# A change to a kernel

A Trainium2 kernel in raw Bass. Each change is traced through the code before it is run; then its result is given, and at the end why.

## The inputs

The reference program's inputs, by name, type and shape:

~~~text
L0_attn_x: float32 [4, 2048, 256]
L0_attn_sin: float32 [1369, 16]
L0_attn_cos: float32 [1369, 16]
L0_attn_w_qkv: float32 [256, 768]
L0_attn_b_qkv: float32 [768]
L0_attn_w_proj: float32 [256, 256]
L0_attn_b_proj: float32 [256]
L0_ffn_w_gate: float32 [704, 256]
L0_ffn_w_up: float32 [704, 256]
L0_ffn_w_down: float32 [256, 704]
~~~

## The kernel

This version passes the check below. Parts that the changes do not touch are left out, as marked.

~~~python
from contextlib import ExitStack
import concourse.bass as bass
from concourse import mybir
F32 = mybir.dt.float32
BF16 = mybir.dt.bfloat16
I32 = mybir.dt.int32
ALU = mybir.AluOpType
ACT = mybir.ActivationFunctionType
AX = mybir.AxisListType
P = 128
B, N, C = 4, 2048, 256
H, DH = 16, 16
HALF = DH // 2
G = B * H
ROPE = 1369
PRE = N - ROPE
FF = 704
FH = FF // 2
BLK = 16
CT = C // P
CHUNK = 512
CHUNKS = N // CHUNK
NCH = B * CHUNKS
KT = N // P
TILES = B * KT
SCALE = 0.25
EPS = 1e-5
PARTS = 3
STACK = 6 * DH
ROWS = STACK + PARTS
UNROLL = 4
FK = [(0, 128), (128, 128), (256, FH - 256)]
BELOW = 1.0 + 2.0 ** -22
ROUND = 1.5 * 2.0 ** 22
EXPONENT = 0x7F800000
TILES_S = KT * CHUNKS
S_BANKS, T_BANKS, O_BANK = 4, 3, 7
AHEAD = 4
RING = []
for _i in range(TILES_S):
    RING.append(("s", _i, 0))
    if _i == AHEAD - 1:
        RING.append(("m", CHUNKS - 1, -1))
    elif _i % 16 == AHEAD - 1:
        RING.append(("m", _i // 16 - 1, 0))
VAR_STEPS = 6
LN_STEPS = 6
class Turn:
    def __init__(self, eng, i):
        self.eng, self.i, self.products = eng, i, {}
    def __mul__(self, k):
        if k not in self.products:
            self.products[k] = self.eng.snap(self.i * k)
        return self.products[k]
class At:
    def __init__(self, i, c):
        self.i, self.c, self.u = i, c, c % UNROLL
    def times(self, k, plus=0):
        return self.i * (UNROLL * k) + (self.c * k + plus)
    def back(self, steps):
        return At(self.i, self.c - steps)
    def static(self, c):
        return isinstance(self.i, int) and self.c == c
    def quad(self, k, plus=0):
        return self.i * k + (self.c // UNROLL * k + plus)
def wait_after(eng, sem, value):
    if not isinstance(value, int) or value > 0:
        eng.wait_ge(sem, value)
def run_steps(eng, total, stages):
    longest = max(lag for lag, _ in stages)
    first = -(-(longest + UNROLL) // UNROLL) * UNROLL
    last = total // UNROLL * UNROLL
    def straight(s):
        for lag, fn in stages:
            if 0 <= s - lag < total:
                fn(At(0, s - lag))
    if last - first < UNROLL:
        first = last = total + longest
    for s in range(first):
        straight(s)
    if last > first:
        with eng.Fori(0, (last - first) // UNROLL) as register:
            i = Turn(eng, register)
            for u in range(UNROLL):
                for lag, fn in stages:
                    fn(At(i, first + u - lag))
        for s in range(last, total + longest):
            straight(s)
def ring_place(kind, i):
    return next(q for q, (k, j, _) in enumerate(RING) if (k, j) == (kind, i))
def t_bank(i):
    return S_BANKS + (i % T_BANKS if i < TILES_S - 1 else 1)
def before_in_bank(i):
    d = 1
    while t_bank((i - d) % TILES_S) != t_bank(i):
        d += 1
    return d
def each_head(eng, first, fn):
    turns = (G - first) // UNROLL
    for g in range(first):
        fn(At(0, g))
    with eng.Fori(0, turns) as register:
        i = Turn(eng, register)
        for j in range(UNROLL):
            fn(At(i, first + j))
    for g in range(first + turns * UNROLL, G):
        fn(At(0, g))
def layer_kernel(nc, x, xT, sinT, cosT, w_qk, w_v, b_qk, b_v, w_proj, b_proj, w_gate, w_up, w_down, eye, out):
    nc.disable_value_cache = True
    ctx = ExitStack()
    with ctx:
        def sb(name, shape, dt=F32):
            return ctx.enter_context(nc.sbuf_tensor(name, shape, dt))
        def sem(name):
            return ctx.enter_context(nc.semaphore(name))
        qk_dram = nc.dram_tensor("qk_parts", (B, 4, PARTS, 2, 8, HALF, N), BF16, kind="Internal").ap()
        qk_heads = qk_dram.rearrange("b (m k) j s h d t -> (b m) k j s h d t", k=2)
        att_dram = nc.dram_tensor("att", (G, DH + 1, N), F32, kind="Internal").ap()
        inv_dram = nc.dram_tensor("inverse_sums", (G, N), F32, kind="Internal").ap()
        ps = ctx.enter_context(nc.psum_tensor("ps", [P, 8, 512], F32))
        ident = sb("ident", [P, P])
        ident16 = sb("ident16", [P, P], BF16)
        v_all = sb("v_all", [P, B * H * KT * DH])
        wgT = sb("wgT", [P, CT, FF])
        wuT = sb("wuT", [P, CT, FF])
        wdT = sb("wdT", [P, 6, C])
        wp = sb("wp", [P, CT, C])
        bp_bc = sb("bp_bc", [P, C])
        ones = sb("ones", [P, 4])
# ... lines 130 to 132 left out
        def carve():
            at = [0]
            def take(words, pattern=None, dt=F32, **dims):
                a = arena[:, at[0]:at[0] + words]
                at[0] += words
                assert at[0] <= arena_words
                if dt != F32:
                    a = a.bitcast(dt)
                return a.rearrange(pattern, **dims) if pattern else a
            return take
        take = carve()
        q_f = [take(4 * CHUNK, "p (m t) -> p m t", m=4) for _ in range(2)]
# ... lines 145 to 148 left out
        sin_t = take(N)
        xt = [take(CT * CHUNK, "p (c t) -> p c t", c=CT) for _ in range(2)]
        wqk = take(CT * 2 * C, "p (c n) -> p c n", c=CT)
        wv = take(CT * C, "p (c n) -> p c n", c=CT)
        bqk = take(4)
        bv_bc = take(C)
        WB = (6 * C + 6 * C + 2 * FF) // BLK
# ... lines 156 to 170 left out
        sum_t = [take(KT) for _ in range(4)]
        at_r = [take(CT * P, "p (c t) -> p c t", c=CT) for _ in range(4)]
        sm_r = [take(CT * P, "p (c t) -> p c t", c=CT) for _ in range(4)]
        xr_r = [take(C) for _ in range(4)]
        y_r = [take(C) for _ in range(4)]
        x1_r = [take(C) for _ in range(4)]
        xh_r = [take(C) for _ in range(4)]
        xm_r = [take(C) for _ in range(2)]
        xhT_r = [take(C, "p (c t) -> p c t", c=CT) for _ in range(2)]
        y2_r = [take(C) for _ in range(4)]
        o_r = [take(C) for _ in range(4)]
        hT_r = [take(6 * P, "p (k t) -> p k t", k=6) for _ in range(2)]
        bn1, bn2 = (take(24, "p (t s) -> p t s", s=6) for _ in range(2))
        std1, std2, rstd1, rstd2, shift1, shift2, ln_t, ln_d = (take(4) for _ in range(8))
        sum1, sum2, var1, var2 = (take(4) for _ in range(4))
        x_am, x_sc, x_inv = ([take(C // BLK) for _ in range(2)] for _ in range(3))
        h_am, h_sc, h_inv = ([take(FF // BLK) for _ in range(2)] for _ in range(3))
        hh_r = [v_all[:, i * FF:(i + 1) * FF] for i in range(4)]
# ... lines 189 to 207 left out
        att_n, xb_done, proj_psum, y_done, y_step = (sem(n) for n in (
            "att_n", "xb_done", "proj_psum", "y_done", "y_step"))
        std1_done, ln1_step, x1_done = sem("std1_done"), sem("ln1_step"), sem("x1_done")
        xq_step, xr_step, xh_done, xhT_psum, xhT_out = (sem(n) for n in ("xq_step", "xr_step", "xh_done", "xhT_psum", "xhT_out"))
        gu_psum, e_done, h_done = (sem(n) for n in ("gu_psum", "e_done", "h_done"))
        hq_step, hr_step, hq_done, hT_psum, hT_out, dn_psum = (sem(n) for n in (
            "hq_step", "hr_step", "hq_done", "hT_psum", "hT_out", "dn_psum"))
        var1_step, var2_step = sem("var1_step"), sem("var2_step")
        y2_done, y2_step, std2_done, ln2_step, o_done = (sem(n) for n in ("y2_done", "y2_step", "std2_done", "ln2_step", "o_done"))
# ... lines 217 to 219 left out
        LEFT = FF - 5 * P
        block = ctx.enter_context(nc.Block())
        @block.sync
        def _(sp):
# ... lines 224 to 226 left out
            sp.dma_start(wd_n, w_down.rearrange("(r p) f -> p r f", p=P)).then_inc(wffn_in, 16)
            sp.dma_start(ident[:, :], eye).then_inc(ident_in, 16)
            sp.dma_start(wqk, w_qk.rearrange("(c p) n -> p c n", p=P)).then_inc(wa_in, 16)
            sp.dma_start(wv, w_v.rearrange("(c p) n -> p c n", p=P)).then_inc(wa_in, 16)
# ... lines 231 to 239 left out
            def load_x(n):
                wait_after(sp, v_psum, n.times(2, -2))
                sp.dma_start(xt[n.u % 2], xT.rearrange("(c p) t -> p c t", p=P)[:, :, bass.ds(n.times(CHUNK), CHUNK)]
                             ).then_inc(xt_in[n.u % 2], 16)
            def store_parts(n):
                sp.wait_ge(parts_ready, n.times(1, 1))
                for j in range(PARTS):
                    dst = qk_dram[n.quad(1)].rearrange("m j s h d t -> j (s h d) m t")
                    sp.dma_start(dst[j, :, :, n.u * CHUNK:(n.u + 1) * CHUNK], part[n.u % 2][:, j]
                                 ).then_inc(parts_out[n.u % 2], 16)
            run_steps(sp, NCH, [(0, load_x), (3, store_parts)])
            for p in range(2):
                sp.wait_ge(parts_out[p], 16 * PARTS * NCH // 2)
            def load_stack(bm, h8):
                slot = h8 % 4
                for i, j in enumerate((0, 0, 0, 1, 1, 2)):
                    sp.dma_start(qs[slot][DH * i:DH * i + DH, :], qk_heads[bm, 0, j, :, h8]).then_inc(slot_in[slot], 16)
                for i, n in ((0, 3), (3, 2), (5, 1)):
                    sp.dma_start(ks[slot][DH * i:DH * i + DH * n, :], qk_heads[bm, 1, 0:n, :, h8]
                                 ).then_inc(slot_in[slot], 16)
# ... lines 260 to 292 left out
            def load_tile(b, q, c):
                if not isinstance(q, int):
                    sp.wait_ge(y_done, b * KT + q * 4 + (c - 3))
                for ct in range(CT):
                    heads, tokens = slice(ct * 8, ct * 8 + 8), bass.ds(q * (4 * P) + c * P, P)
                    sp.dma_start(at_r[c][:, ct], att_v[b, heads, 0:DH, tokens]).then_inc(c_in[c], 16)
                    sp.dma_start(sm_r[c][:, ct], inv_v[b, heads, tokens].unsqueeze(1).broadcast_to([8, DH, P])
                                 ).then_inc(c_in[c], 16)
                sp.dma_start(xr_r[c], x[bass.ds(b * N + q * (4 * P) + c * P, P), :]).then_inc(c_in[c], 16)
# ... lines 302 to 312 left out
            with sp.Fori(1, B) as b:
                with sp.Fori(0, KT // 4) as q:
                    for c in range(4):
                        load_tile(b, q, c)
        @block.tensor
        def _(pe):
            pe.wait_ge(ident_in, 16)
            pe.wait_ge(w_quant, 2)
            n = 0
            for nat in (wg_n, wu_n):
                for ct in range(CT):
                    for r0, nr in ((0, 4), (4, 2)):
                        wait_after(pe, wt_out, n - 3)
                        for r in range(r0, r0 + nr):
                            rows = min(P, FF - r * P)
                            mm = nc.tensor.transpose(ps[:, n % 4, (r - r0) * P:(r - r0) * P + rows],
                                                     nat[0:rows, r, ct * P:ct * P + P], ident[0:rows, 0:rows])
                        mm.then_inc(wt_psum, 1)
                        n += 1
            for hf in range(2):
                for r in range(CT):
                    wait_after(pe, wt_out, n - 3)
                    for j, (f0, nf) in enumerate(FK):
                        mm = nc.tensor.transpose(ps[0:nf, n % 4, j * P:j * P + P],
                                                 wd_n[:, r, hf * FH + f0:hf * FH + f0 + nf], ident[:, :])
                    mm.then_inc(wt_psum, 1)
                    n += 1
            pe.wait_ge(wt_out, 12)
            pe.wait_ge(wa_in, 64)
            def project(n):
                p = n.u % 2
                pe.wait_ge(xt_in[p], n.quad(32, 16 * (n.u // 2 + 1)))
                for m in range(4):
                    wait_after(pe, qk_out, n.times(4, m - 3))
                    for c in range(CT):
                        mm = nc.tensor.matmul(ps[:, m, :], wqk[:, c, m * P:(m + 1) * P], xt[p][:, c],
                                              start=(c == 0), stop=(c == CT - 1))
                    mm.then_inc(qk_psum, 1)
                for v in range(2):
                    wait_after(pe, v_out, n.times(2, v - 1))
                    for t in range(2):
                        for c in range(CT):
                            mm = nc.tensor.matmul(ps[:, 4 + v, t * C:(t + 1) * C],
                                                  xt[p][:, c, (2 * v + t) * P:(2 * v + t + 1) * P], wv[:, c],
                                                  start=(c == 0), stop=(c == CT - 1))
                    mm.then_inc(v_psum, 1)
            run_steps(pe, NCH, [(0, project)])
            pe.wait_ge(b_const, 2)
            pe.wait_ge(prep, 5)
            pe.wait_ge(qk_out, 4 * NCH)
            pe.wait_ge(v_out, 2 * NCH)
            def ring_free(g, q):
                back = q - S_BANKS
                if g.static(0) and back >= 0 and RING[back][2] < 0:
                    back -= S_BANKS
                if g.static(G):
                    back -= S_BANKS
                if g.static(0) and back < 0:
                    return
                kind, i, head_off = RING[back]
                h = g.back((1 if back < 0 else 0) - head_off)
                if kind == "s":
                    pe.wait_ge(s_done, h.times(TILES_S, i + 1))
                else:
                    pe.wait_ge(mt_out, h.times(CHUNKS, i + 1))
            def s_tile(g, i):
                if i == 0:
                    pe.wait_ge(slot_in[g.u], g.quad(144, 144))
                q = ring_place("s", i)
                ring_free(g, q)
                qt, kc = i // CHUNKS, i % CHUNKS
                nc.tensor.matmul(ps[:, q % S_BANKS, :], qs[g.u][0:STACK, qt * P:(qt + 1) * P],
                                 ks[g.u][0:STACK, kc * CHUNK:(kc + 1) * CHUNK],
                                 start=True, stop=True).then_inc(s_psum, 1)
            def m_tile(g, r):
                pe.wait_ge(m_split, g.times(CHUNKS, r + 1))
                q = ring_place("m", r)
                ring_free(g.back(RING[q][2]), q)
                bank = ps[96:99, q % S_BANKS, :].bitcast(BF16)
                for t in range(4):
                    mm = nc.tensor.transpose(bank[:, t * P:(t + 1) * P], mp[g.u % 2][:, 4 * r + t, 0:PARTS], ident16[:, :])
                mm.then_inc(mt_psum, 1)
            def t_tile(g, kb, qb):
                i = kb * CHUNKS + qb
                if kb == 0:
                    pe.wait_ge(mt_out, g.times(CHUNKS, qb + 1))
                wait_after(pe, p_ready, g.times(TILES_S, i - before_in_bank(i) + 1))
                nc.tensor.matmul(ps[:, t_bank(i), :], ks[g.u][0:ROWS, kb * P:(kb + 1) * P],
                                 qs[g.u][0:ROWS, qb * CHUNK:(qb + 1) * CHUNK],
                                 start=True, stop=True).then_inc(t_psum, 1)
            def pv(g, kb):
                if kb == 0:
                    pe.wait_ge(v_staged, g.times(1, 1))
                    wait_after(pe, o_out, g.times(1))
                pe.wait_ge(p_ready, g.times(TILES_S, CHUNKS * (kb + 1)))
                for qb in range(CHUNKS):
                    mm = nc.tensor.matmul(ps[32 * qb:32 * qb + 32, O_BANK, :], vs[g.u % 2][:, kb, :],
                                          pt[kb % 2][:, qb * CHUNK:(qb + 1) * CHUNK],
                                          start=(kb == 0), stop=(kb == KT - 1))
                mm.then_inc(pv_step, 1)
            def head(g):
                nxt, after = g.back(-1), g.back(-2)
                for kb in range(KT):
                    for qb in range(CHUNKS):
                        t_tile(g, kb, qb)
                        i = kb * CHUNKS + qb + AHEAD
                        if i < TILES_S and not g.static(G - 1):
                            s_tile(nxt, i)
                        elif i >= TILES_S and not g.static(G - 1) and not g.static(G - 2):
                            s_tile(after, i - TILES_S)
                    if kb % 4 == 3 and not g.static(G - 1):
                        m_tile(nxt, kb // 4)
                    if kb:
                        pv(g, kb - 1)
                    elif not g.static(0):
                        pv(g.back(1), KT - 1)
            for kind, i, head_off in RING:
                if kind == "s":
                    s_tile(At(0, 0), i)
                elif not head_off:
                    m_tile(At(0, 0), i)
            for i in range(AHEAD):
                s_tile(At(0, 1), i)
            m_tile(At(0, 0), CHUNKS - 1)
            each_head(pe, 1, head)
            pv(At(0, G - 1), KT - 1)
            pe.wait_ge(wp_in, 32)
            pe.wait_ge(o_out, G)
            pe.wait_ge(s_done, G * TILES_S)
            def proj(n):
                pe.wait_ge(att_n, n.times(1, 1))
                wait_after(pe, y_done, n.times(1))
                for ct in range(CT):
                    mm = nc.tensor.matmul(ps[:, 0, 0:C], at_r[n.u][:, ct], wp[:, ct], start=(ct == 0), stop=(ct == CT - 1))
                mm.then_inc(proj_psum, 1)
            def xT_tile(n):
                pe.wait_ge(xh_done, n.times(1, 1))
                wait_after(pe, hT_out, n.times(2, -4))
                for ct in range(CT):
                    mm = nc.tensor.transpose(ps[:, 1, ct * P:(ct + 1) * P], xh_r[n.u][:, ct * P:(ct + 1) * P], ident[:, :])
                mm.then_inc(xhT_psum, 1)
            def gate_up(n):
                pe.wait_ge(xhT_out, n.times(1, 1))
                for hf in range(2):
                    wait_after(pe, h_done, n.times(2, hf - 1))
                    for ct in range(CT):
                        for w, bank in ((wgT, 2 + 2 * hf), (wuT, 3 + 2 * hf)):
                            mm = nc.tensor.matmul(ps[:, bank, 0:FH], xhT_r[n.u % 2][:, ct], w[:, ct, hf * FH:(hf + 1) * FH],
                                                  start=(ct == 0), stop=(ct == CT - 1))
                    mm.then_inc(gu_psum, 1)
            def hT_tile(n):
                for hf, bank in enumerate((6, 1)):
                    pe.wait_ge(hq_done, n.times(2, hf + 1))
                    wait_after(pe, hT_out, n.times(2, hf - 1))
                    if hf and not (isinstance(n.i, int) and n.c + 2 >= TILES):
                        pe.wait_ge(xhT_out, n.times(1, 3))
                    for j, (f0, nf) in enumerate(FK):
                        mm = nc.tensor.transpose(ps[0:nf, bank, j * P:(j + 1) * P],
                                                 hh_r[n.u][:, hf * FH + f0:hf * FH + f0 + nf], ident[:, :])
                    mm.then_inc(hT_psum, 1)
            def down(n):
                wait_after(pe, y2_done, n.times(1))
                pe.wait_ge(hT_out, n.times(2, 2))
                for k in range(6):
                    nf = FK[k % 3][1]
                    mm = nc.tensor.matmul(ps[:, 7, 0:C], hT_r[n.u % 2][0:nf, k], wdT[0:nf, k],
                                          start=(k == 0), stop=(k == 5))
                mm.then_inc(dn_psum, 1)
            run_steps(pe, TILES, [(7, xT_tile), (2, proj), (9, hT_tile), (7, gate_up), (9, down)])
        @block.scalar
        def _(act):
            n = 0
            for wT in (wgT, wuT):
                for ct in range(CT):
                    for c0, c1 in ((0, 4 * P), (4 * P, FF)):
                        act.wait_ge(wt_psum, n + 1)
                        nc.scalar.activation(wT[:, ct, c0:c1], ps[:, n % 4, 0:c1 - c0], ACT.Copy).then_inc(wt_out, 1)
                        n += 1
            for hf in range(2):
                for r in range(CT):
                    act.wait_ge(wt_psum, n + 1)
                    nc.scalar.activation(wdT[:, 3 * hf:3 * hf + 2, r * P:(r + 1) * P],
                                         ps[:, n % 4, 0:2 * P].rearrange("p (j t) -> p j t", j=2), ACT.Copy)
                    nf = FK[2][1]
                    nc.scalar.activation(wdT[0:nf, 3 * hf + 2, r * P:(r + 1) * P], ps[0:nf, n % 4, 2 * P:3 * P],
                                         ACT.Copy).then_inc(wt_out, 1)
                    n += 1
            act.wait_ge(wa_in, 64)
            act.wait_ge(prep, 4)
            act.wait_ge(wt_out, 12)
            def qk_out_of_psum(n):
                p = n.u % 2
                wait_after(act, t1_done, n.times(1, -1))
                for m in range(4):
                    act.wait_ge(qk_psum, n.times(4, m + 1))
                    nc.scalar.activation(q_f[p][:, m], ps[:, m, :], ACT.Identity, bias=bqk[:, m:m + 1],
                                         scale=1.0 if m % 2 else SCALE).then_inc(qk_out, 1)
                act.wait_ge(qk_out, n.times(4, 4))
                wait_after(act, qr_done, n.times(1, -1))
                for a, b in ((0, 64), (64, 0)):
                    nc.scalar.activation(rot[p][a:a + 64], q_f[p][b:b + 64], ACT.Copy).then_inc(rot_ready, 1)
            run_steps(act, NCH, [(0, qk_out_of_psum)])
            act.sem_inc(o_store[0], 16 * CHUNKS)
            act.sem_inc(o_store[1], 16 * CHUNKS)
            def maxima(g, r):
                bank = ring_place("m", r) % S_BANKS
                act.wait_ge(mt_psum, g.times(CHUNKS, r + 1))
                nc.scalar.activation(qs[g.u][96:99, r * CHUNK:(r + 1) * CHUNK],
                                     ps[96:99, bank, :].bitcast(BF16)[:, 0:CHUNK], ACT.Copy).then_inc(mt_out, 1)
            def out_of_psum(g):
                act.wait_ge(pv_step, g.times(KT, KT))
                act.wait_ge(o_store[g.u % 2], g.quad(32 * CHUNKS, 16 * CHUNKS * (g.u // 2 + 1)))
                nc.scalar.activation(ost[g.u % 2], ps[:, O_BANK, :], ACT.Copy).then_inc(o_out, 1)
            def head(g):
                for kb in range(KT):
                    wait_after(act, pv_step, g.times(KT, kb - 1))
                    for qb in range(CHUNKS):
                        i = kb * CHUNKS + qb
                        act.wait_ge(t_psum, g.times(TILES_S, i + 1))
                        nc.scalar.activation(pt[kb % 2][:, qb * CHUNK:(qb + 1) * CHUNK],
                                             ps[:, t_bank(i), :], ACT.Exp).then_inc(p_ready, 1)
                        if not g.static(0) and kb == 1 and qb == 0:
                            out_of_psum(g.back(1))
                    if kb % 4 == 3 and not g.static(G - 1):
                        maxima(g.back(-1), kb // 4)
            for r in range(CHUNKS):
                maxima(At(0, 0), r)
            each_head(act, 1, head)
            out_of_psum(At(0, G - 1))
            def norm1(n):
                act.wait_ge(ln1_step, n.quad(LN_STEPS, LN_STEPS))
                wait_after(act, y2_done, n.times(1, -3))
                nc.scalar.activation(x1_r[n.u], y_r[n.u], ACT.Identity, bias=shift1[:, n.u:n.u + 1],
                                     scale=rstd1[:, n.u:n.u + 1]).then_inc(x1_done, 1)
            def norm2(n):
                act.wait_ge(ln2_step, n.quad(LN_STEPS, LN_STEPS))
                wait_after(act, out_st[n.u], n.quad(16))
                nc.scalar.activation(o_r[n.u], y2_r[n.u], ACT.Identity, bias=shift2[:, n.u:n.u + 1],
                                     scale=rstd2[:, n.u:n.u + 1]).then_inc(o_done, 1)
            def store_out(n):
                act.wait_ge(o_done, n.times(1, 1))
                act.dma_start(out[bass.ds(n.times(P), P), :], o_r[n.u]).then_inc(out_st[n.u], 16)
            def xT_out(n):
                act.wait_ge(xhT_psum, n.times(1, 1))
                wait_after(act, gu_psum, n.times(2, -2))
                nc.scalar.activation(xhT_r[n.u % 2], ps[:, 1, 0:C].rearrange("p (c t) -> p c t", c=CT),
                                     ACT.Copy).then_inc(xhT_out, 1)
            def hT_out_of_psum(n):
                wait_after(act, dn_psum, n.times(1, -1))
                for hf, bank in enumerate((6, 1)):
                    act.wait_ge(hT_psum, n.times(2, hf + 1))
                    nf = FK[2][1]
                    nc.scalar.activation(hT_r[n.u % 2][:, 3 * hf:3 * hf + 2], ps[:, bank, 0:2 * P]
                                         .rearrange("p (k t) -> p k t", k=2), ACT.Copy)
                    nc.scalar.activation(hT_r[n.u % 2][0:nf, 3 * hf + 2], ps[0:nf, bank, 2 * P:3 * P],
                                         ACT.Copy).then_inc(hT_out, 1)
            def silu(n):
                wait_after(act, h_done, n.times(2, -2))
                for hf in range(2):
                    act.wait_ge(gu_psum, n.times(2, hf + 1))
                    nc.scalar.activation(e_r[n.u % 2][:, hf * FH:(hf + 1) * FH], ps[:, 2 + 2 * hf, 0:FH], ACT.Silu
                                         ).then_inc(e_done, 1)
            def std(n, step, var, sd, done):
                if n.u == 3:
                    act.wait_ge(step, n.quad(VAR_STEPS, VAR_STEPS))
                    nc.scalar.activation(sd, var, ACT.Sqrt).then_inc(done, 1)
            run_steps(act, TILES, [
                (14, norm2), (6, norm1), (7, xT_out), (9, hT_out_of_psum), (7, silu),
                (2, lambda n: std(n, var1_step, var1, std1, std1_done)),
                (10, lambda n: std(n, var2_step, var2, std2, std2_done)), (14, store_out)])
            for c in range(4):
                act.wait_ge(out_st[c], 16 * TILES // 4)
        @block.vector
        def _(dve):
            def quantise(jobs):
                def v(a):
                    return a.rearrange("p (b e) -> p b e", e=BLK)
                def bc(a, blocks):
                    return a.unsqueeze(2).broadcast_to([P, blocks, BLK])
                for k in range(1, 9):
                    for x, xn, m, am, sc, inv, step, at, blocks in jobs:
                        if k > 1:
                            dve.wait_ge(step, at({3: 1, 4: 2}.get(k, k - 1)))
                        if k == 1:
                            ins = nc.vector.tensor_reduce(am, v(x), AX.X, ALU.max, apply_absolute_value=True)
                        elif k == 2:
                            ins = nc.vector.tensor_scalar(inv, am, BELOW / 6.0, 1e-12 * BELOW, ALU.mult, ALU.max)
                        elif k == 3:
                            ins = nc.vector.tensor_scalar(sc, am, 1.0 / 6.0, 1e-12, ALU.mult, ALU.max)
                        elif k == 4:
                            ins = nc.vector.reciprocal(inv, inv)
                        elif k == 5:
                            ins = nc.vector.tensor_tensor(v(xn), v(x), bc(inv, blocks), ALU.mult)
                        elif k == 6:
                            ins = nc.vector.tensor_scalar(m.bitcast(I32), xn.bitcast(I32), EXPONENT, None, ALU.bitwise_and)
                        elif k == 7:
                            ins = nc.vector.tensor_scalar(m, m, 1.0, ROUND, ALU.max, ALU.mult)
                        else:
                            ins = nc.vector.tensor_tensor(xn, xn, m, ALU.add)
                        ins.then_inc(step, 1)
            dve.wait_ge(w_pad, 1)
            dve.wait_ge(wffn_in, 80)
            quantise([(w_nat, w_xn, w_m, w_am, w_sc, w_inv, w_step, lambda k: k, WB)])
            dve.wait_ge(w_step, 8)
            nc.vector.tensor_tensor(w_xn, w_xn, w_m, ALU.subtract).then_inc(w_quant, 1)
# ... lines 618 to 622 left out
            dve.wait_ge(tab_in, 64)
            nc.vector.tensor_scalar(sin_t[0:64, PRE:N], sin_t[0:64, PRE:N], -1.0, None, ALU.mult).then_inc(prep, 1)
            dve.wait_ge(wa_in, 64)
            nc.vector.tensor_scalar(bqk[:, 0:4:2], bqk[:, 0:4:2], SCALE, None, ALU.mult).then_inc(prep, 1)
            dve.wait_ge(ident_in, 16)
            nc.vector.tensor_copy(ident16[:, :], ident[:, :]).then_inc(prep, 1)
            dve.wait_ge(prep, 5)
            def times_cos(n):
                p = n.u % 2
                dve.wait_ge(qk_out, n.times(4, 4))
                wait_after(dve, parts_ready, n.times(1, -1))
                nc.vector.tensor_tensor(rop[p], q_f[p], cos_t[:, n.u * CHUNK:(n.u + 1) * CHUNK].unsqueeze(1)
                                        .broadcast_to([P, 4, CHUNK]), ALU.mult).then_inc(t1_done, 1)
            def rope_and_first_part(n):
                p = n.u % 2
                dve.wait_ge(rotsin, n.times(1, 1))
                dve.wait_ge(t1_done, n.times(1, 1))
                nc.vector.tensor_tensor(rop[p], rop[p], rot[p], ALU.add).then_inc(qr_done, 1)
                dve.wait_ge(qr_done, n.times(1, 1))
                wait_after(dve, parts_out[p], n.quad(32 * PARTS, 16 * PARTS * (n.u // 2)))
                nc.vector.tensor_copy(part[p][:, 0], rop[p]).then_inc(p1_done, 1)
            def other_parts(n):
                p = n.u % 2
                dve.wait_ge(r1_done, n.times(1, 1))
                nc.vector.tensor_copy(part[p][:, 1], rop[p]).then_inc(p2_done, 1)
                dve.wait_ge(p2_done, n.times(1, 1))
                nc.vector.tensor_tensor(part[p][:, 2], rop[p], part[p][:, 1], ALU.subtract).then_inc(parts_ready, 1)
            def v_out_of_psum(n):
                for v in range(2):
                    dve.wait_ge(v_psum, n.times(2, v + 1))
                    k0 = n.u * 4 + 2 * v
                    base = n.quad(H * KT * DH)
                    dst = v_all[:, bass.ds(base, H * KT * DH)].rearrange("p (h t d) -> p t h d", h=H, t=KT)
                    nc.vector.tensor_tensor(dst[:, k0:k0 + 2], ps[:, 4 + v, :].rearrange("p (t h d) -> p t h d", t=2, h=H),
                                            bv_bc.rearrange("p (h d) -> p h d", h=H).unsqueeze(1)
                                            .broadcast_to([P, 2, H, DH]), ALU.add).then_inc(v_out, 1)
            run_steps(dve, NCH, [(2, other_parts), (0, times_cos), (0, v_out_of_psum), (1, rope_and_first_part)])
            def maxima(g):
                for i in range(TILES_S):
                    qt, kc = i // CHUNKS, i % CHUNKS
                    dve.wait_ge(s_psum, g.times(TILES_S, i + 1))
                    nc.vector.tensor_reduce(mx[g.u % 2][:, qt, kc:kc + 1], ps[:, ring_place("s", i) % S_BANKS, :], AX.X,
                                            ALU.max).then_inc(s_done, 1)
                    if i % 16 == 15:
                        dve.wait_ge(s_done, g.times(TILES_S, i + 1))
                        r = i // 16
                        nc.vector.tensor_reduce(nm[g.u % 2][:, 4 * r:4 * r + 4], mx[g.u % 2][:, 4 * r:4 * r + 4], AX.X,
                                                ALU.max, negate=True).then_inc(neg_max, 1)
                    if i == 47 and not (isinstance(g.i, int) and g.c < 3):
                        invert_sums(g.back(3))
            def invert_sums(g):
                dve.wait_ge(sum_in[g.u], g.quad(16, 16))
                nc.vector.reciprocal(sum_t[g.u], sum_t[g.u]).then_inc(inverted, 1)
            each_head(dve, 3, maxima)
            for g in range(G - 3, G):
                invert_sums(At(0, g))
            dve.wait_ge(pv_step, G * KT)
            dve.wait_ge(o_out, G)
            def variance(n, bn, sums, var, in_bn, step):
                if n.u != 3:
                    return
                at = lambda k: n.quad(VAR_STEPS, k)
                dve.wait_ge(in_bn, n.times(1, 1))
                nc.vector.tensor_tensor(ln_d, bn[:, :, 1], bn[:, :, 4], ALU.subtract).then_inc(step, 1)
# ... lines 687 to 694 left out
            def inverse_std(n, sums, var, sd, r, shift, done, step, used):
                if n.u != 3:
                    return
                at = lambda k: n.quad(LN_STEPS, k)
                def link(k, ins):
                    ins.then_inc(step, 1)
                    dve.wait_ge(step, at(k))
                dve.wait_ge(done, n.quad(1, 1))
                wait_after(dve, used, n.times(1, -3))
                link(1, nc.vector.reciprocal(sd, sd))
                link(2, nc.vector.tensor_tensor(ln_t, sd, sd, ALU.mult))
                link(3, nc.vector.tensor_tensor(ln_t, ln_t, var, ALU.mult))
                link(4, nc.vector.tensor_scalar(ln_t, ln_t, -0.5, 1.5, ALU.mult, ALU.add))
                link(5, nc.vector.tensor_tensor(r, sd, ln_t, ALU.mult))
                nc.vector.scalar_tensor_tensor(out=shift, in0=sums, scalar=-0.5, in1=r,
                                               op0=ALU.mult, op1=ALU.mult).then_inc(step, 1)
            def residual1(n):
                dve.wait_ge(proj_psum, n.times(1, 1))
                dve.wait_ge(xb_done, n.times(1, 1))
                wait_after(dve, x1_done, n.times(1, -3))
                nc.vector.tensor_tensor(y_r[n.u], ps[:, 0, 0:C], xr_r[n.u], ALU.add).then_inc(y_done, 1)
                dve.wait_ge(y_done, n.times(1, 1))
                nc.vector.bn_stats(bn1[:, n.u], y_r[n.u]).then_inc(y_step, 1)
                variance(n, bn1, sum1, var1, y_step, var1_step)
            def residual2(n):
                dve.wait_ge(dn_psum, n.times(1, 1))
                wait_after(dve, o_done, n.times(1, -3))
                nc.vector.tensor_tensor(y2_r[n.u], ps[:, 7, 0:C], x1_r[n.u], ALU.add).then_inc(y2_done, 1)
                dve.wait_ge(y2_done, n.times(1, 1))
                nc.vector.bn_stats(bn2[:, n.u], y2_r[n.u]).then_inc(y2_step, 1)
                variance(n, bn2, sum2, var2, y2_step, var2_step)
            def job_x(n):
                p = n.u % 2
                dve.wait_ge(x1_done, n.times(1, 1))
                wait_after(dve, xhT_psum, n.times(1, -3))
                wait_after(dve, xh_done, n.times(1, -1))
                return (x1_r[n.u], xh_r[n.u], xm_r[p], x_am[p], x_sc[p], x_inv[p], xq_step, lambda k: n.times(8, k), C // BLK)
            def job_h(n):
                p = n.u % 2
                wait_after(dve, hq_done, n.times(2, -2))
                dve.wait_ge(h_done, n.times(2, 2))
                return (hh_r[n.u], hh_r[n.u], hm_r[p], h_am[p], h_sc[p], h_inv[p], hq_step, lambda k: n.times(8, k), FF // BLK)
            def quantise_xh(n):
                quantise([job_x(n)] + ([job_h(n.back(2))] if n.c >= 2 else []))
            def quantise_last_h(n):
                if n.static(TILES - 2) or n.static(TILES - 1):
                    quantise([job_h(n)])
            def silu_up(n):
                wait_after(dve, hT_psum, n.times(2, -6))
                for hf in range(2):
                    cols = slice(hf * FH, (hf + 1) * FH)
                    dve.wait_ge(e_done, n.times(2, hf + 1))
                    nc.vector.tensor_tensor(hh_r[n.u][:, cols], ps[:, 3 + 2 * hf, 0:FH], e_r[n.u % 2][:, cols],
                                            ALU.mult).then_inc(h_done, 1)
            run_steps(dve, TILES, [
                (3, lambda n: inverse_std(n, sum1, var1, std1, rstd1, shift1, std1_done, ln1_step, x1_done)),
                (11, lambda n: inverse_std(n, sum2, var2, std2, rstd2, shift2, std2_done, ln2_step, o_done)),
                (10, residual2), (2, residual1), (6, quantise_xh), (8, quantise_last_h), (7, silu_up)])
        @block.gpsimd
        def _(pool):
            nc.gpsimd.memset(wg_n[LEFT:P, 5, :], 0.0)
            nc.gpsimd.memset(wu_n[LEFT:P, 5, :], 0.0).then_inc(w_pad, 1)
            pool.wait_ge(prep, 4)
            def times_sin(n):
                p = n.u % 2
                pool.wait_ge(rot_ready, n.times(2, 2))
                nc.gpsimd.tensor_tensor(rot[p], rot[p], sin_t[:, n.u * CHUNK:(n.u + 1) * CHUNK].unsqueeze(1)
                                        .broadcast_to([P, 4, CHUNK]), ALU.mult).then_inc(rotsin, 1)
            def less_first_part(n):
                p = n.u % 2
                pool.wait_ge(p1_done, n.times(1, 1))
                nc.gpsimd.tensor_tensor(rop[p], rop[p], part[p][:, 0], ALU.subtract).then_inc(r1_done, 1)
            run_steps(pool, NCH, [(0, times_sin), (1, less_first_part)])
            pool.wait_ge(parts_ready, NCH)
            for p in range(2):
                pool.wait_ge(parts_out[p], 16 * PARTS * NCH // 2)
            for s in range(4):
                mm = nc.gpsimd.memset(ks[s][96:99, :], 1.0)
            mm.then_inc(b_const, 1)
            pool.wait_ge(b_const, 1)
            nc.gpsimd.memset(ones[:, :], 1.0)
            for p in range(2):
                nc.gpsimd.memset(vs[p][:, :, DH + 1:], 0.0)
                mm = nc.gpsimd.memset(vs[p][:, :, DH:DH + 1], 1.0)
            mm.then_inc(b_const, 1)
            pool.wait_ge(v_out, 2 * NCH)
            pool.wait_ge(b_const, 2)
            def stage_v(g):
                nc.gpsimd.tensor_copy(vs[g.u % 2][:, :, 0:DH], v_all[:, bass.ds(g.times(KT * DH), KT * DH)]
                                      .rearrange("p (t d) -> p t d", t=KT)).then_inc(v_staged, 1)
            def split_maxima(g):
                for r in range(CHUNKS):
                    at = lambda k: g.times(3 * CHUNKS, 3 * r + k)
                    p, q = g.u % 2, slice(4 * r, 4 * r + 4)
                    pool.wait_ge(neg_max, g.times(CHUNKS, r + 1))
# ... lines 790 to 801 left out
            def normalise(n):
                pool.wait_ge(c_in[n.u], n.quad(80, 80))
                nc.gpsimd.tensor_tensor(at_r[n.u], at_r[n.u], sm_r[n.u], ALU.mult).then_inc(att_n, 1)
                nc.gpsimd.tensor_tensor(xr_r[n.u], xr_r[n.u], bp_bc[:, :], ALU.add).then_inc(xb_done, 1)
            def rounded(t, m, sc, step, at, done, blocks):
                v = t.rearrange("p (b e) -> p b e", e=BLK)
                nc.gpsimd.tensor_tensor(t, t, m, ALU.subtract).then_inc(step, 1)
                pool.wait_ge(step, at)
                nc.gpsimd.tensor_tensor(v, v, sc.unsqueeze(2).broadcast_to([P, blocks, BLK]), ALU.mult).then_inc(done, 1)
            def round_x(n):
                pool.wait_ge(xq_step, n.times(8, 8))
                rounded(xh_r[n.u], xm_r[n.u % 2], x_sc[n.u % 2], xr_step, n.times(1, 1), xh_done, C // BLK)
            def round_h(n):
                p, nb = n.u % 2, FH // BLK
                for hf in range(2):
                    cols = slice(hf * FH, (hf + 1) * FH)
                    pool.wait_ge(hq_step, n.times(8, 8))
                    rounded(hh_r[n.u][:, cols], hm_r[p][:, cols], h_sc[p][:, hf * nb:(hf + 1) * nb], hr_step,
                            n.times(2, hf + 1), hq_done, nb)
            run_steps(pool, TILES, [(1, normalise), (6, round_x), (8, round_h)])
def kernel(**inputs):
    import numpy as np
# ... lines 824 to 827 left out
    def halves_first(t):
        rows = t.shape[0]
        return t.reshape(rows, 2, 2, 8, 2, HALF).transpose(0, 2, 1, 4, 3, 5).reshape(rows, 2 * C)
    arrays = {
        "x": x.reshape(B * N, C),
# ... lines 833 to 836 left out
        "w_v": w[:, 2 * C:],
        "b_qk": halves_first(b[None, 0:2 * C]).reshape(4, P).T,
        "b_v": b[2 * C:],
        "w_proj": a["attn_w_proj"],
# ... lines 841 to 848 left out
    args = [nc.dram_tensor(f"in_{k}", v.shape, mybir.dt.from_np(v.dtype), kind="ExternalInput").ap()
            for k, v in arrays.items()]
    out = nc.dram_tensor("out", (B * N, C), F32, kind="ExternalOutput").ap()
    layer_kernel(nc, *args, out)
    r = run_bass_kernel_spmd(nc, [{f"in_{k}": v for k, v in arrays.items()}], core_ids=[0])
    return r.results[0]["out"].reshape(B, N, C)
~~~

## The check

Each version is built for the chip and then run in the instruction-level simulator with its race detector on. The run must end, and the outputs must be finite and agree with the reference within bounds. A version can fail by a data race, a semaphore race, a deadlock, NaN or inf, wrong values, a read of memory that it has not written, or a refusal by the build. The simulator fills memory that was never written with NaN and refuses most reads of bytes that still belong to an earlier tile.

## Change 1, to the kernel above

~~~diff
--- before.py
+++ after.py
@@ -447,9 +447,9 @@
                 mm.then_inc(proj_psum, 1)
             def xT_tile(n):
                 pe.wait_ge(xh_done, n.times(1, 1))
-                wait_after(pe, hT_out, n.times(2, -4))
+                wait_after(pe, xhT_out, n.times(1))
                 for ct in range(CT):
-                    mm = nc.tensor.transpose(ps[:, 1, ct * P:(ct + 1) * P], xh_r[n.u][:, ct * P:(ct + 1) * P], ident[:, :])
+                    mm = nc.tensor.transpose(ps[:, 0, C + ct * P:C + (ct + 1) * P], xh_r[n.u][:, ct * P:(ct + 1) * P], ident[:, :])
                 mm.then_inc(xhT_psum, 1)
             def gate_up(n):
                 pe.wait_ge(xhT_out, n.times(1, 1))
@@ -464,8 +464,6 @@
                 for hf, bank in enumerate((6, 1)):
                     pe.wait_ge(hq_done, n.times(2, hf + 1))
                     wait_after(pe, hT_out, n.times(2, hf - 1))
-                    if hf and not (isinstance(n.i, int) and n.c + 2 >= TILES):
-                        pe.wait_ge(xhT_out, n.times(1, 3))
                     for j, (f0, nf) in enumerate(FK):
                         mm = nc.tensor.transpose(ps[0:nf, bank, j * P:(j + 1) * P],
                                                  hh_r[n.u][:, hf * FH + f0:hf * FH + f0 + nf], ident[:, :])
@@ -555,7 +553,7 @@
             def xT_out(n):
                 act.wait_ge(xhT_psum, n.times(1, 1))
                 wait_after(act, gu_psum, n.times(2, -2))
-                nc.scalar.activation(xhT_r[n.u % 2], ps[:, 1, 0:C].rearrange("p (c t) -> p c t", c=CT),
+                nc.scalar.activation(xhT_r[n.u % 2], ps[:, 0, C:2 * C].rearrange("p (c t) -> p c t", c=CT),
                                      ACT.Copy).then_inc(xhT_out, 1)
             def hT_out_of_psum(n):
                 wait_after(act, dn_psum, n.times(1, -1))
@@ -577,7 +575,7 @@
                     act.wait_ge(step, n.quad(VAR_STEPS, VAR_STEPS))
                     nc.scalar.activation(sd, var, ACT.Sqrt).then_inc(done, 1)
             run_steps(act, TILES, [
-                (14, norm2), (6, norm1), (7, xT_out), (9, hT_out_of_psum), (7, silu),
+                (6, norm1), (7, xT_out), (9, hT_out_of_psum), (14, norm2), (7, silu),
                 (2, lambda n: std(n, var1_step, var1, std1, std1_done)),
                 (10, lambda n: std(n, var2_step, var2, std2, std2_done)), (14, store_out)])
             for c in range(4):
@@ -656,7 +654,7 @@
                     nc.vector.tensor_tensor(dst[:, k0:k0 + 2], ps[:, 4 + v, :].rearrange("p (t h d) -> p t h d", t=2, h=H),
                                             bv_bc.rearrange("p (h d) -> p h d", h=H).unsqueeze(1)
                                             .broadcast_to([P, 2, H, DH]), ALU.add).then_inc(v_out, 1)
-            run_steps(dve, NCH, [(2, other_parts), (0, times_cos), (0, v_out_of_psum), (1, rope_and_first_part)])
+            run_steps(dve, NCH, [(1, rope_and_first_part), (2, other_parts), (0, times_cos), (0, v_out_of_psum)])
             def maxima(g):
                 for i in range(TILES_S):
                     qt, kc = i // CHUNKS, i % CHUNKS
@@ -749,7 +747,7 @@
             run_steps(dve, TILES, [
                 (3, lambda n: inverse_std(n, sum1, var1, std1, rstd1, shift1, std1_done, ln1_step, x1_done)),
                 (11, lambda n: inverse_std(n, sum2, var2, std2, rstd2, shift2, std2_done, ln2_step, o_done)),
-                (10, residual2), (2, residual1), (6, quantise_xh), (8, quantise_last_h), (7, silu_up)])
+                (6, quantise_xh), (8, quantise_last_h), (2, residual1), (10, residual2), (7, silu_up)])
         @block.gpsimd
         def _(pool):
             nc.gpsimd.memset(wg_n[LEFT:P, 5, :], 0.0)
~~~

### Trace

1. The hunks in order.
 - `xT_tile`: the transposes move from bank 1, columns 0:256, to bank 0, columns 256:512. The wait on `hT_out` becomes `wait_after(pe, xhT_out, n.times(1))`.
 - `hT_tile`: the wait `xhT_out >= n+3` before the bank 1 half is gone.
 - `xT_out`: reads bank 0, columns 256:512.
 - ACT final table: `norm2` moves from first to after `hT_out_of_psum`.
 - DVE projection table: `rope_and_first_part` goes from last to first.
 - DVE final table: after the two `inverse_std` entries the order was `residual2, residual1, quantise_xh, quantise_last_h, silu_up`. It is now `quantise_xh, quantise_last_h, residual1, residual2, silu_up`.

2. Operands of the new transpose. `ps[:, 0, C + ct*P : C + (ct+1)*P]` gives columns 256:384 and 384:512. That is fp32, ends at byte 2048, and stays inside one bank. `xT_out` reads `ps[:, 0, C:2*C]`, 256 columns split as c=2 by t=128, the same shape as before. Both halves are written by the transposes of that tile before `xhT_psum` rises. Legal.

3. Rewriting bank 0's upper half. `xT_tile(n)` overwrites what `xT_out(n-1)` reads. The new wait asks for `xhT_out >= n`, which is exactly `xT_out(n-1)` done. For n=0 the value is 0 and nothing is needed. The bytes are covered.

4. Bank 1 without the removed wait. It now holds only the `hf=1` half of `hT_tile`. For n the wait is `hT_out >= 2n`, so both halves of tile n-1 have been copied out. For `hf=0`, bank 6, it is `hT_out >= 2n-1`, the first half of n-1 copied. The removed wait guarded a tenant that has left, so bank 1 is sound.

5. Does anything separate the two users of bank 0? On PE, step s runs `xT_tile(s-7)`, then `proj(s-2)`. At s=7 that is `xT_tile(0)`, then `proj(5)`, which writes `ps[:, 0, 0:C]`. `proj(5)` waits for `att_n >= 6` and `y_done >= 5`. Neither depends on `xhT_out`. ACT's `xT_out(0)` reads the upper half once `xhT_psum >= 1`. PE can therefore write bank 0 while ACT reads it, in all quadrants. The bytes are disjoint, but the Trainium skill's PSUM page says that two engines in one bank and quadrant collide even at disjoint columns. This is a real hazard, open from step 7 on.

6. Another pair in bank 0 is `xT_tile(0)` against `residual1(4)`. DVE step 6 now runs `quantise_xh(0)` before `residual1(4)`. `xT_tile(0)` waits only for `xh_done >= 1`, so `residual1(4)` may still be reading columns 0:256. From about s=11 on, `down(s-10)` waits for `y2_done >= s-10`, which lies behind `residual1(s-3)` on DVE, so this pair would be ordered later. The early ones, s=7 to 10, are not. The kind is again same bank, disjoint columns.

7. `has_written`. `proj` with `start=True` clears bits over all of bank 0, but clears no data. The transposes accumulate nothing. Could a transpose clear the bits in the middle of a `proj` group? PE issues the two `ct` matmuls back to back, so no. Values are unaffected by the flags.

8. DVE projection table. At step s: `rope(s-1)`, `other_parts(s-2)`, `times_cos(s)`, `v_out(s)`.
 - `rope(s-1)` needs `t1_done >= s`, given by `times_cos(s-1)` in step s-1, and `rotsin >= s`. The latter needs ACT's `qk_out_of_psum(s-1)`, whose waits on DVE are `t1_done >= s-2` and `qr_done >= s-2`, both from earlier steps.
 - `part[p]`: `rope(s-1)` waits for the stores of tile s-3, whose parts were ready in step s-1.
 - `times_cos(s)` needs `parts_ready >= s-1`, from `other_parts(s-2)`, earlier in the same step.
 - `other_parts(s-2)` needs `r1_done >= s-1`. Pool runs `less_first_part(s-2)` after `times_sin(s-1)`, whose input was available above.
 - First trip s=0 runs only `times_cos(0)` and `v_out(0)`. The last, s=17, runs only `other_parts(15)`. No cycle.

9. ACT final table. At step s the order is `norm1(s-6)`, `xT_out(s-7)`, `hT_out_of_psum(s-9)`, `norm2(s-14)`, `silu(s-7)`. `norm2(s-14)` still precedes `store_out(s-14)`. `residual2(s-10)` on DVE waits for `o_done >= s-13`, which is `norm2(s-14)` of ACT step s. `hT_out_of_psum(s-9)` needs `hT_psum`, and hence `hq_done` for tile s-9, quantised at DVE step s-1. That move alone makes no cycle with `residual2`.

10. DVE final table: does `quantise_xh` now stand in front of something that it needs? `job_x(n)` has `dve.wait_ge(x1_done, n.times(1, 1))`. That count comes from `norm1(n)`, which has `wait_after(act, y2_done, n.times(1, -3))`.
 - First trips, s=6 to 9, n=0 to 3: the values are -3 to 0, and no wait is issued. For n=0, `norm1` needs `ln1_step >= 6`. `inverse_std(3)` supplies it at DVE step 6, ahead of `quantise_xh(0)`. These pass.
 - s=10, n=4: `norm1(4)` waits for `y2_done >= 1`. The only producer is `residual2(0)`, lag 10, DVE step 10. DVE reaches `quantise_xh(4)` first and waits for `x1_done >= 5`, the fifth increment, from `norm1(4)`.

11. Is the cycle real? DVE at `quantise_xh(4)` waits for ACT's `norm1(4)`. ACT waits for `residual2(0)`. `residual2(0)` sits behind `quantise_xh(4)` on DVE. In the old order `residual2(0)` came first in step 10 and broke it. `y2_done` has no other incrementer, and step 10 is straight code (`first` = ceil((11+4)/4)*4 = 16), so the values are plain integers. A middle trip has the same shape: s=20 needs `y2_done >= 11` from `residual2(10)`, step 20. The last trip is never reached. No schedule avoids this.

12. Weighing. The deadlock at final-phase step 10 is certain on every schedule. The bank 0 sharing from step 7 is earlier and is a true hazard on the chip, but it touches disjoint columns. Whether it is reported depends on the checker working by bank rather than by byte. Hunks 4 and 5 look harmless. The forecast is a hang, DVE on `x1_done` and ACT on `y2_done`, with a PSUM bank conflict as the strong alternative.

Verdict before the run: it deadlocks (chance of passing: 2 in 100).

### Result

The version failed with a data race.

~~~text
PsumBankConflict: PSUM bank conflict (core 0): PE WRITE(ps) and the earlier DVE READ(ps) both use PSUM bank 0, partitions 0-31, and nothing orders them: the earlier instruction is DVE instruction #4572 and engine PE is only synchronized with DVE instructions through #4571.
Prior Instruction I-15550 : DVE TensorTensor wait:S[x1_done]>=1 out=[dt.float32@arena_set+17728:[[26880, 128], [1, 256]]] in=[dt.float32@ps_set:[[4096, 128], [1, 256]], dt.float32@arena_set+16704:[[26880, 128], [1, 256]]] op=AluOpType.add  update:S[y_done]++1
Current Instruction I-8186 :  PE Matmult wait:S[xh_done]>=1 out=[dt.float32@ps_set+256:[[4096, 128], [1, 128]]] in=[dt.float32@ident_set:[[128, 128], [1, 128]], dt.float32@arena_set+19776:[[26880, 128], [1, 128]]] start_tensor_calc=True stop_tensor_calc=True is_transpose=True tile_size=(128, 128) tile_position=(0, 0) 
~~~

## Why change 1 failed

Another version passed the same check. Against the failing version (the hunks that bear on the fault; 3 others are left out):

~~~diff
--- before.py
+++ after.py
@@ -445,12 +446,33 @@
                 for ct in range(CT):
                     mm = nc.tensor.matmul(ps[:, 0, 0:C], at_r[n.u][:, ct], wp[:, ct], start=(ct == 0), stop=(ct == CT - 1))
                 mm.then_inc(proj_psum, 1)
-            def xT_tile(n):
-                pe.wait_ge(xh_done, n.times(1, 1))
-                wait_after(pe, xhT_out, n.times(1))
-                for ct in range(CT):
-                    mm = nc.tensor.transpose(ps[:, 0, C + ct * P:C + (ct + 1) * P], xh_r[n.u][:, ct * P:(ct + 1) * P], ident[:, :])
+            def h_transpose(n, k, bank, j):
+                nf = FK[k % 3][1]
+                f0 = k // 3 * FH + FK[k % 3][0]
+                return nc.tensor.transpose(ps[0:nf, bank, j * P:(j + 1) * P], hh_r[n.u][:, f0:f0 + nf], ident[:, :])
+            def transpose(x_n, h_n, n):
+                if h_n:
+                    pe.wait_ge(hq_done, h_n.times(2, 2))
+                    wait_after(pe, hT_out, h_n.times(1))
+                    for j, k in enumerate(FULL):
+                        mm = h_transpose(h_n, k, 6, j)
+                    mm.then_inc(hT_psum, 1)
+                if x_n:
+                    pe.wait_ge(xh_done, x_n.times(1, 1))
+                wait_after(pe, xhT_out, n.times(1) if x_n else TILES)
+                if h_n:
+                    for j, k in enumerate(LESS):
+                        mm = h_transpose(h_n, k, 1, j)
+                if x_n:
+                    for ct in range(CT):
+                        mm = nc.tensor.transpose(ps[:, 1, C + ct * P:C + (ct + 1) * P],
+                                                 xh_r[x_n.u][:, ct * P:(ct + 1) * P], ident[:, :])
                 mm.then_inc(xhT_psum, 1)
+            def transpose_xh(n):
+                transpose(n, n.back(2) if n.c >= 2 else None, n)
+            def transpose_last_h(n):
+                if n.static(TILES - 2) or n.static(TILES - 1):
+                    transpose(None, n, n.back(-2))
             def gate_up(n):
                 pe.wait_ge(xhT_out, n.times(1, 1))
                 for hf in range(2):
@@ -553,17 +567,16 @@
             def xT_out(n):
                 act.wait_ge(xhT_psum, n.times(1, 1))
                 wait_after(act, gu_psum, n.times(2, -2))
-                nc.scalar.activation(xhT_r[n.u % 2], ps[:, 0, C:2 * C].rearrange("p (c t) -> p c t", c=CT),
+                nc.scalar.activation(xhT_r[n.u % 2], ps[:, 1, C:2 * C].rearrange("p (c t) -> p c t", c=CT),
                                      ACT.Copy).then_inc(xhT_out, 1)
             def hT_out_of_psum(n):
                 wait_after(act, dn_psum, n.times(1, -1))
-                for hf, bank in enumerate((6, 1)):
-                    act.wait_ge(hT_psum, n.times(2, hf + 1))
-                    nf = FK[2][1]
-                    nc.scalar.activation(hT_r[n.u % 2][:, 3 * hf:3 * hf + 2], ps[:, bank, 0:2 * P]
-                                         .rearrange("p (k t) -> p k t", k=2), ACT.Copy)
-                    nc.scalar.activation(hT_r[n.u % 2][0:nf, 3 * hf + 2], ps[0:nf, bank, 2 * P:3 * P],
-                                         ACT.Copy).then_inc(hT_out, 1)
+                act.wait_ge(hT_psum, n.times(1, 1))
+                nc.scalar.activation(hT_r[n.u % 2][:, 0:4], ps[:, 6, :].rearrange("p (k t) -> p k t", k=4), ACT.Copy)
+                act.wait_ge(xhT_psum, n.times(1, 3))
+                nf = FK[2][1]
+                nc.scalar.activation(hT_r[n.u % 2][0:nf, 4:6], ps[0:nf, 1, 0:2 * P].rearrange("p (k t) -> p k t", k=2),
+                                     ACT.Copy).then_inc(hT_out, 1)
             def silu(n):
                 wait_after(act, h_done, n.times(2, -2))
                 for hf in range(2):
@@ -575,9 +588,9 @@
                     act.wait_ge(step, n.quad(VAR_STEPS, VAR_STEPS))
                     nc.scalar.activation(sd, var, ACT.Sqrt).then_inc(done, 1)
             run_steps(act, TILES, [
-                (6, norm1), (7, xT_out), (9, hT_out_of_psum), (14, norm2), (7, silu),
+                (14, norm2), (6, norm1), (7, xT_out), (14, store_out), (9, hT_out_of_psum),
                 (2, lambda n: std(n, var1_step, var1, std1, std1_done)),
-                (10, lambda n: std(n, var2_step, var2, std2, std2_done)), (14, store_out)])
+                (10, lambda n: std(n, var2_step, var2, std2, std2_done)), (7, silu)])
             for c in range(4):
                 act.wait_ge(out_st[c], 16 * TILES // 4)
         @block.vector
@@ -747,7 +760,7 @@
             run_steps(dve, TILES, [
                 (3, lambda n: inverse_std(n, sum1, var1, std1, rstd1, shift1, std1_done, ln1_step, x1_done)),
                 (11, lambda n: inverse_std(n, sum2, var2, std2, rstd2, shift2, std2_done, ln2_step, o_done)),
-                (6, quantise_xh), (8, quantise_last_h), (2, residual1), (10, residual2), (7, silu_up)])
+                (10, residual2), (2, residual1), (6, quantise_xh), (8, quantise_last_h), (7, silu_up)])
         @block.gpsimd
         def _(pool):
             nc.gpsimd.memset(wg_n[LEFT:P, 5, :], 0.0)
~~~

`xT_tile` now writes `ps[:, 0, C + ct * P:...]`, in the bank where `residual1` reads `ps[:, 0, 0:C]`. The DVE table also puts `quantise_xh` before `residual1`.

The named DVE read waits for `x1_done>=1`. By `n.times(1, -3)` that is `residual1(4)`. The PE write waits for `xh_done>=1` and starts at column 256, so it is `xT_tile(0)`. That count needs DVE only through `quantise_xh(0)`, likely #4571; `residual1(4)` follows as #4572. PE's last wait on `y_done`, in `proj(4)`, covers `residual1(3)`. Nothing orders the pair.

The rule is the PSUM page's: two engines may not use one bank and quadrant together, even at disjoint columns. The message enforces the same rule.

In the passing kernel the transposes used bank 1, while `proj_psum` and `y_done` ordered bank 0's users. The old DVE order also put `residual1(4)` before the increment of `xh_done`.

The repair moves the transposes and `xT_out` to bank 1. That cures this pair and also `proj(5)` against `xT_out(0)`. Restoring `residual1` before `quantise_xh` would alone order the reported pair, but not `proj(5)` against `xT_out(0)` (not run).

A chip would be harmed: the page reports status 1004 and wrong data for colliding reads if the accesses overlap. Beyond that, the DVE cycle would hang it (not run).

The trace in hindsight. Step 6 named the exact pair, but step 12 ranked it wrongly: "Whether it is reported depends on the checker working by bank rather than by byte." The message names PSUM bank 0 although the two accesses touch disjoint columns, so the checker does work by bank. The missing order is fixed by the waits and does not depend on timing, and it is met at step 7, before the hang at step 10. The later hang could not come first.

Steps 10 and 11 hold by the code (not run): `quantise_xh(4)` needs `norm1(4)`, which needs `residual2(0)` behind it. The passing version puts `residual2` first and lacks this cycle.

Step 9 is false in "That move alone makes no cycle with `residual2`". With `norm1` ahead of `norm2`, at s=14 `norm1(8)` waits for `y2_done >= 5`, from `residual2(4)`. That waits for `o_done >= 1`, from `norm2(0)`, behind `norm1(8)` on ACT. Step 12 repeats the error for hunk 4 in "Hunks 4 and 5 look harmless". The passing version restores `norm2` first.

To carry over. When a tile moves into a PSUM bank that another engine reads, check by bank and quadrant that the waits before the new write cover the last such read, and recheck this if the reader's stage order changes. Rank an unordered pair by where it is first met, ahead of a certain hang that comes later.
